# A change to a kernel

A Trainium2 kernel in Tile. Each change is traced through the code before it is run; then its result is given, and at the end why.

## The inputs

The reference program's inputs, by name, type and shape:

~~~text
x: float32 [32, 128, 2048]
cond_128: float32 [32, 128]
fside_S_0: float32 [128]
L0_cond_W0: float32 [128, 128]
L0_cond_b0: float32 [128]
L0_cond_W1: float32 [128, 128]
L0_cond_b1: float32 [128]
L0_cond_W2: float32 [128, 8]
L0_cond_b2: float32 [8]
L0_cond_weight: float32 [8, 128, 128, 1]
L0_cond_bias_k: float32 [8, 128]
L0_ffn_W: float32 [2048, 2048]
L0_ffn_bias: float32 [2048]
L0_ffn_A: float32 [16, 16, 2048]
L0_ffn_Bf: float32 [16, 2048, 16]
L0_ffn_coeffs: float32 [16]
L0_ffn_scales: float32 [16]
L1_cond_weight: float32 [128, 32, 9]
L1_cond_c_weight: float32 [128, 128]
L1_ffn_up: float32 [16, 128, 512]
L1_ffn_down: float32 [16, 512, 128]
L1_ffn_perm: int32 [2048]
~~~

## The kernel

This version passes the check below.

~~~python
from contextlib import ExitStack
import concourse.bass as bass
import concourse.tile as tile
from concourse import mybir
from concourse.masks import make_identity
from concourse._compat import with_exitstack
FP = mybir.dt.float32
I32 = mybir.dt.int32
AF = mybir.ActivationFunctionType
ALU = mybir.AluOpType
AX = mybir.AxisListType
PSUM = bass.MemoryType.PSUM
DRAM = bass.MemoryType.DRAM
P = 128
B = 32
L = 2048
QW = 512
KEXP = 8
GR = 4
GC = 32
TAPS = 9
NPH = 4
NK = 4
NM = QW // NK
NQ = QW // 2
NCH = L // P
NH = 16
MC = 4
GB = 4
NG = B // GB
GT = GB * P
SLOTS = 26
SMALLS = (
    ("cond", B), ("W0", P), ("b0", 1), ("W1", P), ("b1", 1), ("W2", KEXP), ("b2", KEXP),
    ("bias_k", KEXP), ("cw", GR * P), ("fside", GR),
)
ROUNDS = ("P1", "P2", "P6", "P7", "P5", "P3", "P4")
PAIRS = {
    "P1": (1, 2, 3), "P2": (0, 1, 2), "P6": (0, 1, 2, 3), "P7": (0, 1, 2, 3),
    "P5": (0, 1, 2, 3), "P3": (0, 1, 2, 3), "P4": (0,),
}
ENDS = ("P1", "P4")
@with_exitstack
def adaln_ffn_kernel(
    ctx: ExitStack,
    tc: tile.TileContext,
    x: bass.AP,
    xT: bass.AP,
    smalls: bass.AP,
    mixT: bass.AP,
    WT: bass.AP,
    fbias: bass.AP,
    A: bass.AP,
    BfT: bass.AP,
    coeffs: bass.AP,
    toep: bass.AP,
    ffw: bass.AP,
    perm: bass.AP,
    out: bass.AP,
):
    nc = tc.nc
    dram = ctx.enter_context(tc.tile_pool(name="dram", bufs=1, space=DRAM))
    const = ctx.enter_context(tc.tile_pool(name="const", bufs=1))
    agp = ctx.enter_context(tc.tile_pool(name="agp", bufs=2))
    big = ctx.enter_context(tc.tile_pool(name="big", bufs=SLOTS))
    psum = ctx.enter_context(tc.tile_pool(name="psum", bufs=1, space=PSUM))
    banks = [psum.tile([P, QW], FP, name=f"bank{i}", tag=f"bank{i}") for i in range(8)]
    def slot(name, shape=(P, L)):
        return big.tile(list(shape), FP, name=name, tag="s")
    def bank():
        return banks.pop(0)
    def done(*ps):
        banks.extend(ps)
    def halves(t):
        return [t[:, r * NQ : (r + 1) * NQ] for r in range(2)]
    def scratch(name, shape=(P, L)):
        return dram.tile(list(shape), FP, name=name, tag=name)
    hx_d = [scratch(f"hx_d{g}", (L, 2, GT)) for g in range(NG)]
    wb_d = {
        (kh, oh, kc): scratch(f"wb_d{kh}{oh}{kc}")
        for kh in range(2) for oh in range(2) for kc in range(4)
    }
    t2_d = {kc: scratch(f"t2_d{kc}") for kc in range(4)}
    w1_d = scratch("w1_d", (1, L))
    red_d = scratch("red_d", (P, L // GC))
    tw_d = scratch("tw_d")
    te_d = scratch("te_d", (P, KEXP * P))
    ag_d = [scratch(f"ag_d{i}") for i in range(B // NCH)]
    part_d = {
        (n, g): scratch(f"{n}_d{g}")
        for n in ("s2", "p1", "u1", "u2", "u3", "c00", "c01", "c10", "c11")
        for g in range(NG)
    }
    mix = const.tile([P, KEXP, P], FP, name="mix", tag="mix")
    att_bc = const.tile([P, B * KEXP], FP, name="att_bc", tag="att_bc")
    aggb = const.tile([P, B], FP, name="aggb", tag="aggb")
    ctxb = const.tile([P, GR, B], FP, name="ctxb", tag="ctxb")
    ctx34 = const.tile([P, GR, B], FP, name="ctx34", tag="ctx34")
    pos = const.tile([P, NH], I32, name="pos", tag="pos")
    row = const.tile([P, NH], I32, name="row", tag="row")
    orow = const.tile([P, NG, NH], I32, name="orow", tag="orow")
    wsc = const.tile([P, 2], FP, name="wsc", tag="wsc")
    cs = const.tile([P, 4], FP, name="cs", tag="cs")
    a_sb = [slot(f"a_sb{h}", (P, 4, 2, 2, P)) for h in range(2)]
    bf_sb = [slot(f"bf_sb{h}", (P, 2, 2, QW)) for h in range(2)]
    def a_load(h, k0, k1):
        nc.sync.dma_start(
            a_sb[h][:, k0:k1].rearrange("p k c t i -> p (k c t i)"),
            A[:, (4 * h + k0) * QW : (4 * h + k1) * QW],
        )
    def a_scale(h, k0, k1):
        for c in range(2):
            cols = a_sb[h][:, k0:k1, c]
            nc.vector.tensor_scalar(cols, cols, wsc[:, c : c + 1], None, ALU.mult)
    def b_load(h, q, o0=0, n=QW, eng=nc.sync):
        eng.dma_start(bf_sb[h][:, q, :, o0 : o0 + n], BfT[:, 2 * h + q, :, o0 : o0 + n])
    def warm_up():
        t = slot("warm", (P, QW))
        nc.vector.memset(t, 0.0)
        pw = bank()
        for n in (QW, QW, NQ):
            nc.tensor.matmul(pw[:, 0:n], lhsT=t[:, 0:P], rhs=t[:, 0:n], start=True, stop=True)
        done(pw)
    wsum = slot("wsum", (P, 2, 2, QW))
    def w_load(kh, oh, kc):
        t = slot(f"w_{kh}{oh}{kc}", (P, 2, 2, QW))
        nc.sync.dma_start(t.rearrange("p k o c -> p (k o c)"), WT[kh, oh, kc])
        return t
    def w_store(k, t):
        nc.gpsimd.dma_start(wb_d[k], t.rearrange("p k o c -> p (k o c)"))
    def w_make(k, t, between=lambda: None):
        kh, oh, kc = k
        for oi in range(2):
            for ki in range(2):
                pw = bank()
                n = QW // 2 if k == (0, 0, 0) and oi == 0 else QW
                for o0 in range(0, QW, n):
                    for c in range(2):
                        nc.tensor.matmul(
                            pw[:, o0 : o0 + n], lhsT=a_sb[kh][:, kc, c, ki],
                            rhs=bf_sb[oh][:, oi, c, o0 : o0 + n], start=(c == 0), stop=(c == 1),
                        )
                nc.vector.tensor_tensor(t[:, ki, oi], pw, t[:, ki, oi], ALU.add)
                done(pw)
                between()
        w_store(k, t)
    def a_combine(kh, tt):
        s = slot(f"sa_{kh}", (P, 4, 4, P))
        x11, x12, x21, x22 = (a_sb[kh][:, :, c, ki] for ki in range(2) for c in range(2))
        tt(s[:, 0], x21, x22, ALU.add)
        tt(s[:, 1], s[:, 0], x11, ALU.subtract)
        tt(s[:, 2], x11, x21, ALU.subtract)
        tt(s[:, 3], x12, s[:, 1], ALU.subtract)
        return {
            "P1": x11, "P2": x12, "P3": s[:, 3], "P4": x22,
            "P5": s[:, 0], "P6": s[:, 1], "P7": s[:, 2],
        }
    def b_combine(oh, tt):
        t = slot(f"tb_{oh}", (P, 4, QW))
        b11, b12, b21, b22 = (bf_sb[oh][:, oi, c] for c in range(2) for oi in range(2))
        parts = [
            (t[:, 0], b12, b11), (t[:, 1], b22, t[:, 0]), (t[:, 2], b22, b12), (t[:, 3], b21, t[:, 1])
        ]
        def part():
            if parts:
                tt(*parts.pop(0), ALU.subtract)
        return part, {
            "P1": b11, "P2": b21, "P3": b22, "P4": t[:, 3],
            "P5": t[:, 0], "P6": t[:, 1], "P7": t[:, 2],
        }
    def w_make_two(ks, ts, sa, tb):
        pxs, pys, pzs = ([bank() for _ in ks] for _ in range(3))
        def product(n, ps, first, last, ki, oi):
            for (_, _, kc), p, t in zip(ks, ps, ts):
                nc.tensor.matmul(
                    p, lhsT=sa[n][:, kc], rhs=tb[n], start=first, stop=last, skip_group_check=True
                )
                nc.vector.tensor_tensor(t[:, ki, oi], p, t[:, ki, oi], ALU.add)
        product("P1", pxs, True, False, 0, 0)
        product("P2", pzs, True, True, 0, 0)
        done(*pzs)
        product("P6", pxs, False, False, 0, 1)
        product("P5", pys, True, False, 1, 1)
        product("P7", pxs, False, False, 1, 1)
        product("P3", pys, False, True, 0, 1)
        done(*pys)
        product("P4", pxs, False, True, 1, 0)
        done(*pxs)
        for k, t in zip(ks, ts):
            w_store(k, t)
    def row_sums(oh, t):
        for ki in range(2):
            nc.vector.tensor_tensor(wsum[:, oh], wsum[:, oh], t[:, ki], ALU.add)
    def inner_weights(name, ts, between=lambda kc: None):
        t1, t2, t4 = (slot(f"{name}_t{k}", (P, 4, QW)) for k in (1, 2, 4))
        tt = nc.gpsimd.tensor_tensor
        for kc, t in enumerate(ts):
            between(kc)
            b11, b12, b21, b22 = (t[:, ki, oi] for ki in range(2) for oi in range(2))
            tt(t1[:, kc], b12, b11, ALU.subtract)
            tt(t2[:, kc], b22, t1[:, kc], ALU.subtract)
            tt(t4[:, kc], b21, t2[:, kc], ALU.subtract)
        for t in ts:
            tt(t[:, 0, 1], t[:, 1, 1], t[:, 0, 1], ALU.subtract)
        return {
            "t4": t4,
            "P1": [t[:, 0, 0] for t in ts], "P2": [t[:, 1, 0] for t in ts],
            "P3": [t[:, 1, 1] for t in ts], "P7": [t[:, 0, 1] for t in ts],
            "P4": [t4[:, kc] for kc in range(4)], "P5": [t1[:, kc] for kc in range(4)],
            "P6": [t2[:, kc] for kc in range(4)],
        }
    def x_load(g, tp, kh):
        t = slot(f"xt_{g}{tp}{kh}", (P, 2, 2, QW))
        nc.sync.dma_start(t.rearrange("p k s c -> p (k s c)"), xT[g, tp, kh])
        return t
    def part_load(n, g, shape=(P, 2, 2, QW)):
        t = slot(f"{n}_{g}", shape)
        nc.sync.dma_start(t.rearrange("p k s c -> p (k s c)"), part_d[n, g])
        return t
    def part_store(n, g, t, eng=nc.gpsimd):
        eng.dma_start(part_d[n, g], t.rearrange("p k s c -> p (k s c)"))
    def pieces(out, a, b, op):
        for i in range(2):
            for j in range(2):
                nc.gpsimd.tensor_tensor(out[:, i, j], a[:, i, j], b[:, i, j], op)
    def x_loads(r, g):
        return {
            "P1": lambda: [x_load(g, 0, 0)],
            "P2": lambda: [x_load(g, 0, 1)],
            "P6": lambda: [x_load(g, 1, 0), x_load(g, 1, 1), x_load(g, 0, 0)],
            "P7": lambda: [x_load(g, 0, 0), x_load(g, 1, 0)],
            "P5": lambda: [x_load(g, 1, 0), x_load(g, 1, 1)],
            "P4": lambda: [x_load(g, 1, 1)],
            "P3": lambda: [x_load(g, 0, 1), part_load("s2", g)],
        }[r]()
    def x_combine(r, g, ts):
        a = ts[0]
        tt = nc.gpsimd.tensor_tensor
        if r == "P6":
            b, a, c = ts
            pieces(b, b, a, ALU.add)
            pieces(a, b, c, ALU.subtract)
            part_store("s2", g, a)
        if r in ("P7", "P5", "P3"):
            pieces(a, a, ts[1], ALU.add if r == "P5" else ALU.subtract)
        xa[steps.index((r, g))] = a
        s = slot(f"s_{r}{g}", (P, 4, QW))
        a11, a12, a21, a22 = a[:, 0, 0], a[:, 1, 0], a[:, 0, 1], a[:, 1, 1]
        tt(s[:, 0], a21, a22, ALU.add)
        tt(s[:, 1], s[:, 0], a11, ALU.subtract)
        tt(s[:, 2], a11, a21, ALU.subtract)
        tt(s[:, 3], a12, s[:, 1], ALU.subtract)
        return {
            "P1": a11, "P2": a12, "P3": s[:, 3], "P4": a22,
            "P5": s[:, 0], "P6": s[:, 1], "P7": s[:, 2],
        }
    xa = {}
    ADDED = {
        "P1": [(None, "p1")],
        "P2": [("p1", "c00")],
        "P6": [("p1", "u1")],
        "P7": [("u1", "u2")],
        "P5": [("u1", "u3"), ("u2", "c11")],
        "P4": [("u2", "c10")],
        "P3": [("u3", "c01")],
    }
    def multiply(r, g, lhs, rhs, olds, between):
        px, py, pz = bank(), bank(), bank()
        accs = olds if olds[0] is not None else [slot(f"m_{r}{g}", (P, 2, 2, QW))]
        fresh = set()
        def add(si, oi, ps):
            for acc in accs:
                to = acc[:, si, oi]
                if olds[0] is not None or (si, oi) in fresh:
                    nc.vector.tensor_tensor(to, ps, to, ALU.add)
                else:
                    nc.scalar.copy(to, ps)
            fresh.add((si, oi))
        def product(k, ps, first, last):
            for kc in range(4):
                nc.tensor.matmul(
                    ps, lhsT=lhs[k][:, bass.ts(kc, P)], rhs=rhs[k][kc],
                    start=first and kc == 0, stop=last and kc == 3, skip_group_check=True,
                )
        product("P1", px, True, False)
        add(0, 0, px)
        between(0)
        product("P2", pz, True, True)
        add(0, 0, pz)
        done(pz)
        between(1)
        product("P6", px, False, False)
        add(0, 1, px)
        between(2)
        product("P5", py, True, False)
        add(1, 1, py)
        between(3)
        product("P7", px, False, False)
        add(1, 1, px)
        between(4)
        product("P3", py, False, True)
        add(0, 1, py)
        done(py)
        between(5)
        product("P4", px, False, True)
        add(1, 0, px)
        done(px)
        for (_, new), acc in zip(ADDED[r], accs):
            part_store(new, g, acc, nc.sync)
    def third_weights(name, rhs):
        others, quarters = [], []
        for i, k in enumerate(("P2", "P4")):
            t = slot(f"{name}_q{i}", (P, 4, 2, NQ))
            q = {"P1": [], "P2": [], "P3": [], "P4": [], "P5": [], "P6": [], "P7": []}
            for kc in range(2):
                (r11, r12), (r21, r22) = (halves(rhs[k][2 * h + kc]) for h in range(2))
                for n, r in zip(q, (r11, r21, r22, t[:, 3, kc], t[:, 0, kc], t[:, 1, kc], t[:, 2, kc])):
                    q[n].append(r)
                if i == 0:
                    tt = nc.gpsimd.tensor_tensor
                    tt(t[:, 0, kc], r12, r11, ALU.subtract)
                    tt(t[:, 1, kc], r22, t[:, 0, kc], ALU.subtract)
                    others.append((t[:, 2, kc], r22, r12))
                    others.append((t[:, 3, kc], r21, t[:, 1, kc]))
            quarters.append(q)
        for op in others:
            nc.gpsimd.tensor_tensor(*op, ALU.subtract)
        (r11, r12), (r21, r22) = (
            [rhs["t4"][:, 2 * h : 2 * h + 2, n * NQ : (n + 1) * NQ] for n in range(2)]
            for h in range(2)
        )
        ops = [
            (t[:, 0], r12, r11), (t[:, 1], r22, t[:, 0]), (t[:, 2], r22, r12), (t[:, 3], r21, t[:, 1])
        ]
        return quarters, ops
    def in_pair(r, g):
        return g // 2 in PAIRS[r]
    def third_inputs(i, eng):
        (x11, x12), (x21, x22) = (
            [xa[n][:, 1, :, h * NQ : (h + 1) * NQ] for h in range(2)] for n in (i, i + 1)
        )
        tt = eng.tensor_tensor
        t = slot(f"sq_{i}", (P, 4, 2, NQ))
        tt(t[:, 0], x21, x22, ALU.add)
        tt(t[:, 1], t[:, 0], x11, ALU.subtract)
        tt(t[:, 2], x11, x21, ALU.subtract)
        tt(t[:, 3], x12, t[:, 1], ALU.subtract)
        return {
            "P1": x11, "P2": x12, "P3": t[:, 3], "P4": x22,
            "P5": t[:, 0], "P6": t[:, 1], "P7": t[:, 2],
        }
    def multiply_third(r, g, lhs, rhs, olds, between, quarters, sq):
        px, py = bank(), bank()
        accs = olds if olds[0] is not None else [slot(f"m_{r}{g}", (P, 2, 2, QW))]
        fresh = set()
        if sq:
            both = [held.pop(), accs]
        def add(si, oi, ps):
            for acc in accs:
                to = acc[:, si, oi]
                if olds[0] is not None or (si, oi) in fresh:
                    nc.vector.tensor_tensor(to, ps, to, ALU.add)
                else:
                    nc.scalar.copy(to, ps)
            fresh.add((si, oi))
        def product(k, ps, first, last):
            for kc in range(4):
                nc.tensor.matmul(
                    ps, lhsT=lhs[k][:, bass.ts(kc, P)], rhs=rhs[k][kc],
                    start=first and kc == 0, stop=last and kc == 3, skip_group_check=True,
                )
        def quarter(k, to):
            if k in ("P1", "P5", "P2"):
                qs[k] = bank()
            ps = qs[{"P6": "P1", "P7": "P1", "P4": "P1", "P3": "P5"}.get(k, k)]
            first, last = k in ("P1", "P2", "P5"), k in ("P2", "P3", "P4")
            for i, out in enumerate(halves(ps)):
                for kc in range(2):
                    nc.tensor.matmul(
                        out, lhsT=sq[k][:, i, bass.ts(kc, P)], rhs=quarters[i][k][kc],
                        start=first and i == 0 and kc == 0, stop=last and i == 1 and kc == 1,
                        skip_group_check=True,
                    )
            b, h = to
            for acc in both[b]:
                part = acc[:, :, 0, h * NQ : (h + 1) * NQ]
                nc.vector.tensor_tensor(
                    part, ps.rearrange("p (s n) -> p s n", s=2), part, ALU.add
                )
            if last:
                done(ps)
        qs = {}
        turns = [
            (("P1", (0, 0)), ("P2", (0, 0))), (("P6", (0, 1)), ("P5", (1, 1))),
            (("P7", (1, 1)), ("P3", (0, 1))), (("P4", (1, 0)),),
        ]
        def turn(n, now):
            if sq and now:
                for k, to in turns[n]:
                    quarter(k, to)
        early = r not in ENDS
        product("P1", px, True, False)
        add(0, 0, px)
        between(0)
        turn(0, early)
        product("P5", py, True, False)
        add(1, 1, py)
        between(1)
        turn(1, early)
        product("P6", px, False, False)
        add(0, 1, px)
        between(2)
        turn(2, early)
        product("P3", py, False, True)
        add(0, 1, py)
        done(py)
        between(3)
        turn(3, early)
        product("P7", px, False, True)
        add(1, 1, px)
        add(1, 0, px)
        done(px)
        turn(0, not early)
        between(4)
        turn(1, not early)
        turn(2, not early)
        between(5)
        turn(3, not early)
        if not sq:
            held.append(accs)
            return
        for b, accs in enumerate(both):
            for (_, new), acc in zip(ADDED[r], accs):
                part_store(new, g - 1 + b, acc, nc.sync)
    held = []
    def outer_weights(r, kc):
        def get(d):
            t = slot(f"wo_{r}{kc}", (P, 2, 2, QW))
            nc.sync.dma_start(t.rearrange("p k o c -> p (k o c)"), d)
            return t
        def w(kh, oh):
            return wb_d[kh, oh, kc]
        srcs = {
            "P6": [w(1, 1), w(0, 1), w(0, 0)],
            "P7": [w(1, 1), w(0, 1)],
            "P5": [w(0, 1), w(0, 0)],
            "P4": [w(1, 0), t2_d[kc]],
            "P3": [w(1, 1)],
        }[r]
        ts = [get(d) for d in srcs]
        def combine():
            if len(ts) > 1:
                pieces(ts[0], ts[0], ts[1], ALU.subtract)
            if len(ts) > 2:
                pieces(ts[0], ts[0], ts[2], ALU.add)
                nc.gpsimd.dma_start(t2_d[kc], ts[0].rearrange("p k o c -> p (k o c)"))
            return ts[0]
        return combine
    ags = {}
    late, ins, pms, xgs, x1ts, va, vb, hts, open_ = {}, {}, {}, {}, {}, {}, {}, {}, {}
    def mixed_kernel(b, ks):
        if ks[0] == 0:
            ags[b] = agp.tile([P, P], FP, name=f"ags_{b}", tag="ag")
        ag = ags[b]
        for k in ks:
            att = att_bc[:, b * KEXP + k : b * KEXP + k + 1]
            if k == 0:
                nc.vector.tensor_scalar(ag, mix[:, 0], att, None, ALU.mult)
            else:
                nc.vector.scalar_tensor_tensor(ag, mix[:, k], att, ag, ALU.mult, ALU.add)
        if ks[-1] == KEXP - 1:
            nc.scalar.dma_start(ag_d[b // NCH][:, bass.ts(b % NCH, P)], ags.pop(b))
    def mix_loads(b):
        g, tp, s = b // GB, b % GB // 2, b % 2
        ag = agp.tile([P, P], FP, name=f"agl_{b}", tag="ag")
        nc.sync.dma_start(ag, ag_d[b // NCH][:, bass.ts(b % NCH, P)])
        u = slot(f"u_{b}", (P, NPH, QW))
        for oh in range(2):
            nc.sync.dma_start(
                u[:, 2 * oh : 2 * oh + 2].rearrange("p o c -> p (o c)"),
                part_d[f"c{tp}{oh}", g][:, s * 1024 : (s + 1) * 1024],
            )
        xt = slot(f"x_{b}", (P, NPH, QW))
        nc.sync.dma_start(xt.rearrange("p f n -> p (f n)"), x[b])
        ins[b] = u, xt, ag
    def mix_bias(b):
        xt = ins[b][1]
        for f in range(NPH):
            nc.gpsimd.tensor_tensor(xt[:, f], xt[:, f], late["fb"][:, f], ALU.add)
    def mix_begin(b):
        pms[b] = [bank() for f in range(NPH)]
        for f, pm in enumerate(pms[b]):
            nc.scalar.mul(pm, late["w1"][:, f], aggb[:, b : b + 1])
    def mix_work(b):
        u, xt, ag = ins.pop(b)
        c, j = divmod(b, 2)
        if j == 0:
            xgs[c] = [slot(f"xg_{c}_{i}", (P, 2, 2, QW)) for i in range(2)]
        for f, pm in enumerate(pms.pop(b)):
            nc.tensor.matmul(
                pm, lhsT=ag, rhs=u[:, f], start=False, stop=True, skip_group_check=True
            )
            nc.vector.tensor_tensor(xt[:, f], pm, xt[:, f], ALU.add)
            done(pm)
            for i in range(2):
                nc.sync.dma_start(
                    xgs[c][i][f * GC : (f + 1) * GC, :, j], xt[i * 2 * GC : (i + 1) * 2 * GC, f]
                )
    def store(c, o, h, t):
        g, j = c // 2, c % 2
        nc.sync.dma_start(
            hx_d[g][:, o, j * 2 * P : (j + 1) * 2 * P].rearrange(
                "(p h s) t -> p h s t", h=2, s=2 * NM // GC
            )[:, h],
            t.rearrange("p k s j r c -> p (k s) (j r c)"),
        )
    def rows_tile(name):
        return slot(name, (P, 2, NM // GC, 2, GR, GC))
    def rows(t, k, i, v):
        for r in range(2):
            nc.vector.transpose(
                t[:, k, :, :, 2 * i + r].rearrange("p s j c -> p j s c"),
                v[:, r].rearrange("p j (s c) -> p j s c", c=GC),
            )
    def residual_rows(c, j, h):
        if j == 0:
            x1ts[c, h] = rows_tile(f"x1t_{c}{h}")
        t = x1ts[c, h]
        for k in range(2):
            for i in range(2):
                n0 = (2 * h + k) * NM
                nc.vector.transpose(
                    t[:, k, :, j, 2 * i : 2 * i + 2].rearrange("p s r c -> p r s c"),
                    xgs[c][i][:, :, j, n0 : n0 + NM].rearrange("p r (s c) -> p r s c", c=GC),
                )
        if j == 1:
            store(c, 1, h, x1ts.pop((c, h)))
    def conv_inputs(c, i, part):
        xg = xgs[c][i].rearrange("p r j n -> p (r j) n")
        d = [xg[:, :, k * NM : (k + 1) * NM] for k in range(NK)]
        tt, stt = nc.vector.tensor_tensor, nc.vector.scalar_tensor_tensor
        low, high = xg[:, :, 0 : 2 * NM], xg[:, :, 2 * NM : 4 * NM]
        if i == 0 and part == 0:
            vb[c] = slot(f"vb_{c}", (P, 2, 2, 4 * NM))
        if part < 2:
            if part == 0:
                va[c, i] = slot(f"va_{c}{i}", (P, 4, 4 * NM))
            v = [va[c, i][:, q].rearrange("p (r m) -> p r m", r=4) for q in range(4)]
            oes = [
                vb[c][:, h].rearrange("p q (r m) -> p (q r m)", r=4).rearrange(
                    "p (r k m) -> p r (k m)", r=4, k=2
                )
                for h in (1 - i, i)
            ]
            (o0, e0), (o1, e1) = ((t[:, :, 0:NM], t[:, :, NM : 2 * NM]) for t in oes)
            if part == 0:
                stt(oes[0], low, -4.0, high, ALU.mult, ALU.add)
                tt(v[0], e0, o0, ALU.add)
                tt(oes[1], high, low, ALU.subtract)
                stt(v[2], o1, 2.0, e1, ALU.mult, ALU.add)
            else:
                tt(v[1], e0, o0, ALU.subtract)
                stt(v[3], o1, -2.0, e1, ALU.mult, ALU.add)
        else:
            v0, v5 = (vb[c][:, i, q].rearrange("p (r m) -> p r m", r=4) for q in range(2))
            stt(v0, d[1], -5.0, d[3], ALU.mult, ALU.add)
            stt(v5, d[2], -1.25, d[0], ALU.mult, ALU.add)
            w0, w5 = v0[:, :, 1:NM], v5[:, :, 0 : NM - 1]
            stt(w0, d[3][:, :, 0 : NM - 1], 4.0, w0, ALU.mult, ALU.add)
            stt(w5, d[0][:, :, 1:NM], 0.25, w5, ALU.mult, ALU.add)
    def conv_product(ps, k, i, v, first, last):
        for r, (out, rhs) in enumerate(zip(halves(ps), halves(v))):
            w = late["tw"][:, k - 1] if 1 <= k <= 4 else late["te"][:, k // 5]
            nc.tensor.matmul(
                out, lhsT=w[:, 2 * i + r], rhs=rhs,
                start=first and r == 0, stop=last and r == 1, skip_group_check=True,
            )
    def biased(out, ps, c, i, bias, scale):
        for r in range(2):
            for j in range(2):
                part = slice((2 * r + j) * NM, (2 * r + j + 1) * NM)
                b = 2 * c + j
                nc.scalar.activation(
                    out[:, part], ps[:, part], AF.Identity,
                    bias=bias[:, 2 * i + r, b : b + 1], scale=scale,
                )
    def conv_tile(n):
        return late["cv"][:, n]
    def conv_begin(c, i):
        px, py = bank(), bank()
        v = va[c, i]
        conv_product(px, 1, i, v[:, 0], True, False)
        conv_product(py, 3, i, v[:, 2], True, False)
        q, s = conv_tile(0), conv_tile(1)
        biased(q, px, c, i, ctxb, 2.0)
        nc.scalar.mul(s, py, 2.0)
        open_[c, i] = px, py, q, s
    def conv_middle(c, i):
        px, py, q, s = open_[c, i]
        v = va[c, i]
        conv_product(px, 2, i, v[:, 1], False, False)
        conv_product(py, 4, i, v[:, 3], False, True)
        r = conv_tile(2)
        biased(r, py, c, i, ctxb, 2.0)
        nc.vector.tensor_tensor(q, q, px, ALU.subtract)
        nc.vector.tensor_tensor(s, s, py, ALU.subtract)
        nc.vector.tensor_tensor(v[:, 2], px, r, ALU.add)
        done(py)
        open_[c, i] = px, q, s, r
    def conv_end(c, i):
        px, q, s, r = open_.pop((c, i))
        y = va[c, i]
        pd = bank()
        conv_product(pd, 5, i, vb[c][:, i, 1], True, True)
        conv_product(px, 0, i, vb[c][:, i, 0], False, True)
        stt = nc.vector.scalar_tensor_tensor
        nc.vector.tensor_tensor(y[:, 1], q, s, ALU.add)
        stt(q, s, 4.0, q, ALU.mult, ALU.add)
        nc.vector.tensor_tensor(y[:, 3], pd, q, ALU.add)
        biased(y[:, 0], px, c, i, ctx34, 1.0)
        done(pd, px)
        stt(y[:, 0], r, 0.25, y[:, 0], ALU.mult, ALU.add)
    def conv_rows(c, i):
        if i == 0:
            hts[c] = [rows_tile(f"ht_{c}{h}") for h in range(2)]
        y = va.pop((c, i))
        for k in (1, 2, 3, 0):
            rows(hts[c][k // 2], k % 2, i, y[:, k].rearrange("p (r j m) -> p r j m", r=2, j=2))
        if i == 1:
            for h, t in enumerate(hts.pop(c)):
                store(c, 0, h, t)
    def stage(k, f):
        for c in range(B // 2):
            n = k - (8 * c - 21)
            if -2 <= n <= 9:
                f(c, n)
    def stage_first(c, n):
        if n in (-2, 1):
            mix_loads(2 * c + (n == 1))
        if n in (-1, 2):
            mix_bias(2 * c + (n == 2))
    def stage_second(c, n):
        if n in (6, 9):
            conv_middle(c, int(n == 9))
        if n in (5, 8):
            conv_inputs(c, int(n == 8), 1)
        if n in (0, 2):
            mix_begin(2 * c + n // 2)
    def stage_third(k):
        stage(k, third_products)
        stage(k, third_rest)
    def third_products(c, n):
        if n in (5, 8):
            conv_begin(c, int(n == 8))
        if n in (6, 9):
            conv_end(c, int(n == 9))
        if n in (0, 2):
            mix_work(2 * c + n // 2)
    def third_rest(c, n):
        if n in (6, 9):
            conv_rows(c, int(n == 9))
        if n == 3:
            residual_rows(c, 0, 0)
            residual_rows(c, 0, 1)
        if n in (4, 5, 7, 8):
            conv_inputs(c, int(n > 5), 2 * (n in (5, 8)))
        if n in (4, 5):
            residual_rows(c, 1, n - 4)
        if n == 8:
            xgs.pop(c)
    ws = []
    t_ring, gl_ring = [], []
    def rings():
        for i in range(3):
            t = slot(f"t_{i}", (P, 2, 2, GT))
            t_ring.extend(t[:, j] for j in range(2))
        for i in range(2):
            t = slot(f"gl_{i}", (P, MC, GT))
            gl_ring.extend(t[:, m] for m in range(MC))
    def gather(g, h, t):
        nc.gpsimd.indirect_dma_start(
            out=t.rearrange("p k t -> p (k t)"), out_offset=None,
            in_=hx_d[g].rearrange("l k t -> l (k t)"),
            in_offset=bass.IndirectOffsetOnAxis(ap=row[:, h : h + 1], axis=0),
        )
    def gather_two(k):
        for i in range(2):
            ts[k + i] = t_ring.pop(0)
            gather(*heads[k + i], ts[k + i])
    def ffn_up(g, h, t):
        gl = [gl_ring.pop(0) for m in range(MC)]
        w = ws[h // 2][:, h % 2]
        for m in range(MC):
            pu = bank()
            nc.tensor.matmul(
                pu, lhsT=w[:, m * P : (m + 1) * P], rhs=t[:, 0], start=True, stop=True
            )
            nc.scalar.activation(gl[m], pu, AF.Gelu)
            done(pu)
        return gl
    def ffn_down(g, h, gl, t):
        pd = bank()
        w = ws[h // 2][:, h % 2]
        for m in range(MC):
            nc.tensor.matmul(
                pd, lhsT=w[:, (MC + m) * P : (MC + m + 1) * P], rhs=gl[m],
                start=(m == 0), stop=(m == MC - 1),
            )
        gl_ring.extend(gl)
        nc.vector.tensor_tensor(t[:, 1], pd, t[:, 1], ALU.add)
        done(pd)
        nc.gpsimd.indirect_dma_start(
            out=out, out_offset=bass.IndirectOffsetOnAxis(ap=orow[:, g, h : h + 1], axis=0),
            in_=t[:, 1], in_offset=None,
        )
        t_ring.append(t)
    def pair(k):
        t = slot(f"ws{k}", (P, 2, 8 * P))
        nc.sync.dma_start(t.rearrange("p h w -> p (h w)"), ffw[k])
        ws.append(t)
    def late_loads():
        late["cv"] = slot("cv", (P, NPH, QW))
        late["tw"] = slot("tw_l", (P, 4, GR, P))
        nc.sync.dma_start(late["tw"].rearrange("p k r c -> p (k r c)"), tw_d)
        late["w1"] = slot("w1", (P, NPH, QW))
        nc.sync.dma_start(late["w1"].rearrange("p f n -> p (f n)"), w1_d.to_broadcast([P, L]))
        late["fb"] = slot("fb", (P, NPH, QW))
        nc.sync.dma_start(
            late["fb"].rearrange("p f n -> p (f n)"), fbias.to_broadcast([P, L])
        )
    def small():
        sm = slot("small")
        used = [0]
        def take(rows, cols):
            used[0] += cols
            return sm[0:rows, used[0] - cols : used[0]]
        cond_s, w0, b0s, w1, b1s, w2, b2s, bk, cw, fb = (take(P, n) for _, n in SMALLS)
        nc.scalar.dma_start(sm[:, 0 : used[0]], smalls)
        nc.scalar.dma_start(pos, perm)
        nc.scalar.dma_start(mix, mixT)
        h0, h1 = take(P, B), take(P, B)
        lg, ex, att = (take(B, KEXP) for _ in range(3))
        mx, su, rs = (take(B, 1) for _ in range(3))
        adiag = take(B, B * KEXP)
        ones = take(P, P)
        nc.gpsimd.memset(ones, 1.0)
        ident = take(B, B)
        make_identity(nc, ident)
        yield
        p0 = bank()
        nc.tensor.matmul(p0[:, :B], lhsT=w0, rhs=cond_s, start=True, stop=True)
        nc.scalar.activation(h0, p0[:, :B], AF.Gelu, bias=b0s)
        done(p0)
        yield
        p1 = bank()
        nc.tensor.matmul(p1[:, :B], lhsT=w1, rhs=h0, start=True, stop=True)
        nc.scalar.activation(h1, p1[:, :B], AF.Gelu, bias=b1s)
        done(p1)
        yield
        p2 = bank()
        nc.tensor.matmul(p2[:B, :KEXP], lhsT=h1, rhs=w2, start=True, stop=True)
        nc.vector.tensor_tensor(lg, p2[:B, :KEXP], b2s[0:B], ALU.add)
        done(p2)
        nc.vector.tensor_reduce(mx, lg, AX.X, ALU.max)
        nc.vector.tensor_scalar(lg, lg, mx, None, ALU.subtract)
        nc.scalar.activation(ex, lg, AF.Exp)
        nc.vector.tensor_reduce(su, ex, AX.X, ALU.add)
        nc.vector.reciprocal(rs, su)
        nc.vector.tensor_scalar(att, ex, rs, None, ALU.mult)
        nc.vector.tensor_tensor(
            adiag.rearrange("b (c k) -> b c k", k=KEXP),
            ident.unsqueeze(2).to_broadcast([B, B, KEXP]),
            att.unsqueeze(1).to_broadcast([B, B, KEXP]),
            ALU.mult,
        )
        yield
        p3 = bank()
        nc.tensor.matmul(p3[:, : B * KEXP], lhsT=ones[0:B], rhs=adiag, start=True, stop=True)
        nc.vector.tensor_copy(att_bc, p3[:, : B * KEXP])
        done(p3)
        ab = att_bc.rearrange("p (b k) -> p b k", k=KEXP)
        nc.vector.tensor_scalar(aggb, ab[:, :, 0], bk[:, 0:1], None, ALU.mult)
        for k in range(1, KEXP):
            nc.vector.scalar_tensor_tensor(
                aggb, ab[:, :, k], bk[:, k : k + 1], aggb, ALU.mult, ALU.add
            )
        yield
        for r in range(GR):
            p4 = bank()
            nc.tensor.matmul(
                p4[:, :B], lhsT=cw[:, r * P : (r + 1) * P], rhs=cond_s, start=True, stop=True
            )
            nc.vector.tensor_scalar(ctxb[:, r], p4[:, :B], fb[:, r : r + 1], None, ALU.add)
            done(p4)
        nc.vector.tensor_scalar(ctx34, ctxb, 0.75, None, ALU.mult)
        yield
        while len(made) < 16:
            yield
        wsq = slot("wsq", (P, NPH, 16, GC))
        red, four = take(P, 4 * 16), take(GC, 4 * 4 * 16)
        col, line = take(GC, 4 * 16), take(GC, 4 * 16)
        for o in range(NPH):
            nc.vector.transpose(wsq[:, o].rearrange("p j c -> p (j c)"), wsum[:, o // 2, o % 2])
            nc.vector.tensor_reduce(red[:, o * 16 : (o + 1) * 16], wsq[:, o], AX.X, ALU.add)
        yield
        nc.scalar.dma_start(red_d, red)
        yield
        nc.scalar.dma_start(
            four.rearrange("c (g j) -> c g j", g=4), red_d.rearrange("(g c) j -> c g j", g=4)
        )
        yield
        nc.vector.tensor_reduce(col, four.rearrange("c (g j) -> c j g", g=4), AX.X, ALU.add)
        nc.vector.transpose(line, col)
        yield
        nc.scalar.dma_start(
            w1_d.rearrange("u (h j c) -> (u j) h c", h=2, c=GC),
            line.rearrange("j (h c) -> j h c", c=GC),
        )
        yield
        tw, t1 = slot("tw", (P, 4, GR, P)), slot("t1", (P, 4, GR, P))
        nc.sync.dma_start(t1[:, 0:3], toep)
        yield
        yield
        T0, T1, T2 = (t1[:, i] for i in range(3))
        stt = nc.vector.scalar_tensor_tensor
        nc.vector.tensor_tensor(tw[:, 1], T0, T2, ALU.add)
        nc.scalar.mul(tw[:, 1], tw[:, 1], -1 / 6)
        yield
        stt(tw[:, 0], T1, -1 / 6, tw[:, 1], ALU.mult, ALU.add)
        stt(tw[:, 1], T1, 1 / 6, tw[:, 1], ALU.mult, ALU.add)
        yield
        stt(tw[:, 3], T2, 4.0, T0, ALU.mult, ALU.add)
        nc.scalar.mul(tw[:, 3], tw[:, 3], 1 / 12)
        yield
        stt(tw[:, 2], T1, 1 / 6, tw[:, 3], ALU.mult, ALU.add)
        stt(tw[:, 3], T1, -1 / 6, tw[:, 3], ALU.mult, ALU.add)
        nc.sync.dma_start(tw_d, tw.rearrange("p k r c -> p (k r c)"))
        yield
        nc.scalar.mul(T0, T0, 0.25)
        nc.scalar.mul(T1, T2, 4.0)
        nc.sync.dma_start(te_d, t1[:, 0:2].rearrange("p k r c -> p (k r c)"))
        yield
        nc.vector.tensor_scalar(row, pos, 3, 9, ALU.bitwise_and, ALU.logical_shift_left)
        nc.vector.tensor_scalar(
            orow[:, 0], pos, 0x1FC, None, ALU.bitwise_and
        )
        yield
        nc.vector.tensor_scalar(orow[:, 1], pos, 9, None, ALU.logical_shift_right)
        nc.vector.tensor_tensor(row, row, orow[:, 0], ALU.add)
        yield
        nc.vector.tensor_tensor(row, row, orow[:, 1], ALU.add)
        for g in range(NG):
            nc.vector.tensor_scalar(orow[:, g], pos, g * L, None, ALU.add)
            if g % 2 == 1:
                yield
    ctx.enter_context(tc.manual_schedule())
    made = []
    blocks = [
        (kh, oh, kc) for kh, oh in ((0, 0), (0, 1), (1, 1), (1, 0)) for kc in range(4)
    ]
    steps = [(r, g) for r in ROUNDS for g in range(NG)]
    warm_up()
    nc.scalar.dma_start(cs, coeffs)
    nc.vector.tensor_tensor(wsc, cs[:, 0:2], cs[:, 2:4], ALU.mult)
    a_load(0, 0, 1)
    a_scale(0, 0, 1)
    b_load(0, 0, 0, QW // 2, nc.scalar)
    b_load(0, 0, QW // 2, QW // 2)
    b_load(0, 1)
    a_load(0, 1, 4)
    a_scale(0, 1, 4)
    wt = {k: w_load(*k) for k in blocks[0:2]}
    for q in range(2):
        b_load(1, q)
    wt[blocks[2]] = w_load(*blocks[2])
    xs = {0: [x_load(0, 0, 0)]}
    wt[blocks[3]] = w_load(*blocks[3])
    for k in blocks[4:6]:
        wt[k] = w_load(*k)
    nc.gpsimd.memset(wsum, 0.0)
    lhs, sa, tb = {}, {}, {}
    sa[0] = a_combine(0, nc.gpsimd.tensor_tensor)
    first = [wt.pop(k) for k in blocks[0:4]]
    part, tb[1] = b_combine(1, nc.vector.tensor_tensor)
    def make_first(kc):
        t = first[kc]
        if kc == 3:
            w_make(blocks[kc], t, part)
        else:
            w_make(blocks[kc], t)
        made.append(blocks[kc])
        if kc == 2:
            lhs[0] = x_combine(*steps[0], xs.pop(0))
        nc.gpsimd.tensor_tensor(wsum[:, 0, 1], wsum[:, 0, 1], t[:, 0, 1], ALU.add)
    rhs = inner_weights("P1", first, make_first)
    a_load(1, 0, 4)
    unsummed, unsummed_first = [], list(first)
    olds = {}
    chain = small()
    nxt, waiting, ts, quarter_ops = {}, {}, {}, []
    heads = [(g, h) for g in range(NG) for h in range(NH)]
    def olds_load(i):
        r, g = steps[i]
        olds[i] = [old and part_load(old, g) for old, _ in ADDED[r]]
    for i, (r, g) in enumerate(steps):
        ri = i // NG
        last_round = ri + 1 == len(ROUNDS)
        if i + 1 < len(steps):
            if i + 1 not in xs:
                xs[i + 1] = x_loads(*steps[i + 1])
            if not last_round:
                lhs[i + 1] = x_combine(*steps[i + 1], xs.pop(i + 1))
                if g == 2 * PAIRS[r][0]:
                    quarters, quarter_ops = third_weights(r, rhs)
                if in_pair(r, g) and g % 2 == 0 and g > 0 and r != "P6":
                    sq = third_inputs(i, nc.gpsimd)
        if i == 0:
            olds_load(0)
        if i + 1 < len(steps) and not last_round and i != NG - 1:
            olds_load(i + 1)
        ahead = i + 2 < len(steps) and ri > 0 and not last_round
        if ahead and steps[i + 2][0] != "P6":
            xs[i + 2] = x_loads(*steps[i + 2])
        if g == NG - (1 if ri else 2) and ri < len(ROUNDS) - 1:
            nxt = inner_weights(ROUNDS[ri + 1], [nxt[kc] for kc in range(4)])
        if ri == 0:
            ks = blocks[4 + 2 * g : 6 + 2 * g]
            if ks:
                two = [wt.pop(k) for k in ks]
                w_make_two(ks, two, sa[ks[0][0]], tb[ks[0][1]])
                made.extend(ks)
                if g == 1:
                    a_scale(1, 0, 4)
                    sa[1] = a_combine(1, nc.gpsimd.tensor_tensor)
                if g == 3:
                    part, tb[0] = b_combine(0, nc.gpsimd.tensor_tensor)
                    for _ in range(4):
                        part()
                for k, t in zip(ks, two):
                    unsummed.append((k[1], t))
                    if k[:2] == (1, 0):
                        nxt[k[2]] = t
        elif ri + 1 < len(ROUNDS):
            for k, combine in waiting.items():
                nxt[k] = combine()
            waiting = {}
            if 2 <= g < 6:
                waiting[g - 2] = outer_weights(ROUNDS[ri + 1], g - 2)
        if last_round and g == 0:
            quarters, quarter_ops = third_weights(r, rhs)
            late_loads()
        if last_round and g == 2:
            late["te"] = mix.rearrange("p (k r) c -> p k r c", k=2)
            nc.sync.dma_start(mix.rearrange("p k c -> p (k c)"), te_d)
        k0 = 3 * (g - NG)
        if last_round:
            stage(k0, stage_first)
        def between(j):
            b = (ri - 1) * (NG - 2) + g + 1 if ri > 0 else g - (NG - 2)
            if (g in range(1, NG - 1) if ri > 0 else g >= NG - 2) and b < B and j < KEXP // 2:
                mixed_kernel(b, (2 * j, 2 * j + 1))
            if ri == 0 and j == 2:
                for k in blocks[6 + 2 * g : 8 + 2 * g]:
                    wt[k] = w_load(*k)
            if j < 4 and quarter_ops:
                nc.vector.tensor_tensor(*quarter_ops.pop(0), ALU.subtract)
            if i == NG - 1 and j == 3:
                olds_load(i + 1)
            if j == 3 and ahead and steps[i + 2][0] == "P6":
                xs[i + 2] = x_loads(*steps[i + 2])
            if ri == 0 and j in (1, 3) and unsummed:
                row_sums(*unsummed.pop())
            if ri == 0 and j == 5 and unsummed_first:
                t = unsummed_first.pop(0)
                tt = nc.vector.tensor_tensor
                tt(wsum[:, 0, 0], wsum[:, 0, 0], t[:, 0, 0], ALU.add)
                tt(wsum[:, 0], wsum[:, 0], t[:, 1], ALU.add)
            if last_round:
                if j == 3 and i + 1 < len(steps):
                    lhs[i + 1] = x_combine(*steps[i + 1], xs.pop(i + 1))
                    olds_load(i + 1)
                if j == 4 and i + 2 < len(steps):
                    xs[i + 2] = x_loads(*steps[i + 2])
                if j in (2, 4):
                    stage(k0 + j // 2, stage_first)
                if j % 2:
                    stage_third(k0 + j // 2)
                else:
                    stage(k0 + j // 2, stage_second)
        if in_pair(r, g):
            multiply_third(
                r, g, lhs.pop(i), rhs, olds.pop(i), between, quarters, sq if g % 2 else None
            )
        else:
            multiply(r, g, lhs.pop(i), rhs, olds.pop(i), between)
        xa.pop(i - 1, None)
        if in_pair(r, g) and g % 2 == 0 and (g == 0 or r == "P6" or last_round):
            sq = third_inputs(i, nc.gpsimd if r in ENDS else nc.vector)
        next(chain, None)
        if i > 4:
            next(chain, None)
        if last_round and g >= 6:
            pair(g - 6)
        if last_round and g == 7:
            rings()
            gather_two(0)
        if g == NG - 1 and ri + 1 < len(ROUNDS):
            rhs = nxt
            nxt = {}
    before = None
    for k, (g, h) in enumerate(heads):
        if k % 2 == 0 and k + 2 < len(heads):
            gather_two(k + 2)
        stage(k, stage_first)
        if k % 2 == 0 and k // 2 + 2 < NH // 2:
            pair(k // 2 + 2)
        t = ts.pop(k)
        gl = ffn_up(g, h, t)
        stage(k, stage_second)
        if before is not None:
            ffn_down(*before)
        stage_third(k)
        before = (g, h, gl, t)
    ffn_down(*before)
def kernel(**inputs):
    import numpy as np
    import concourse.bacc as bacc
    from concourse.bass_utils import run_bass_kernel_spmd
    a = {k: np.asarray(v) for k, v in inputs.items()}
    order = np.arange(L).reshape(NM, NK, NPH).transpose(2, 1, 0).ravel()
    chan = np.arange(P).reshape(2, 2, GC).transpose(0, 2, 1).ravel()
    cw = a["L1_cond_weight"].reshape(GR, GC, GC, TAPS)
    toep = np.zeros((NPH, GC, 3, GR, NPH, GC), cw.dtype)
    for i in range(NPH):
        for j in range(NPH):
            for s in range(3):
                k = NPH * (s - 1) + i - j + TAPS // 2
                if 0 <= k < TAPS:
                    toep[i, :, s, :, j, :] = cw[:, :, :, k].transpose(2, 0, 1)
    A = a["L0_ffn_A"].reshape(2, P, 2, 2, 4, P)
    BfT = a["L0_ffn_Bf"].transpose(0, 2, 1).reshape(2, P, L)
    WT = a["L0_ffn_W"].T[:, order].reshape(2, 2, 4, P, 2, 2, QW)
    xT = a["x"].reshape(NG, 2, 2, P, 2, 2, 4, P)
    down = a["L1_ffn_down"].reshape(NH, MC, P, P).transpose(0, 2, 1, 3).reshape(NH, P, MC * P)
    ffw = np.concatenate([a["L1_ffn_up"], down], axis=2)
    cw1 = a["L1_cond_c_weight"].T.reshape(P, GR, 1, GC)
    smalls = {
        "cond": a["cond_128"].T,
        "W0": a["L0_cond_W0"],
        "b0": a["L0_cond_b0"],
        "W1": a["L0_cond_W1"],
        "b1": a["L0_cond_b1"],
        "W2": a["L0_cond_W2"],
        "b2": np.tile(a["L0_cond_b2"], (P, 1)),
        "bias_k": a["L0_cond_bias_k"].T[chan],
        "cw": np.tile(cw1, (1, 1, NPH, 1)),
        "fside": np.tile(a["fside_S_0"].reshape(GR, GC).T, (NPH, 1)),
    }
    laid = {
        "x": a["x"][:, chan][:, :, order],
        "xT": xT.transpose(0, 1, 4, 7, 5, 2, 6, 3).reshape(NG, 2, 2, P, L),
        "smalls": np.concatenate([smalls[n].reshape(P, w) for n, w in SMALLS], axis=1),
        "mixT": a["L0_cond_weight"][..., 0].transpose(2, 0, 1)[:, :, chan],
        "WT": WT.transpose(0, 4, 2, 3, 1, 5, 6).reshape(2, 2, 4, P, L),
        "fbias": a["L0_ffn_bias"].reshape(1, L)[:, order],
        "A": A.transpose(1, 2, 4, 0, 3, 5).reshape(P, 2 * L),
        "BfT": BfT[:, :, order].reshape(2, P, 4, QW).transpose(1, 2, 0, 3),
        "coeffs": np.concatenate(
            [np.repeat(a[f"L0_ffn_{n}"], 16).reshape(2, P).T for n in ("coeffs", "scales")], axis=1
        ),
        "toep": toep.reshape(P, 3, GR, P),
        "ffw": ffw.reshape(NH // 2, 2, P, 8 * P).transpose(0, 2, 1, 3).reshape(NH // 2, P, L),
        "perm": a["L1_ffn_perm"].reshape(NH, P).T,
    }
    nc = bacc.Bacc("TRN2", target_bir_lowering=False, num_devices=1, dynamic_dma_scratch_size=8192)
    arrays, args = {}, []
    for name, v in laid.items():
        v = np.ascontiguousarray(v)
        arrays[f"in_{name}"] = v
        args.append(
            nc.dram_tensor(f"in_{name}", v.shape, mybir.dt.from_np(v.dtype), kind="ExternalInput").ap()
        )
    args.append(nc.dram_tensor("out_0", (NG * L, GT), FP, kind="ExternalOutput").ap())
    with tile.TileContext(nc) as tc:
        adaln_ffn_kernel(tc, *args)
    r = run_bass_kernel_spmd(nc, [arrays], core_ids=[0])
    o = r.results[0]["out_0"].reshape(NG, L, GB, P)
    return np.ascontiguousarray(o.transpose(0, 2, 3, 1)).reshape(B, P, L)
~~~

## The check

Each version is built for the chip and then run in the instruction-level simulator with its race detector on. The run must end, and the outputs must be finite and agree with the reference within bounds. A version can fail by a data race, a semaphore race, a deadlock, NaN or inf, wrong values, a read of memory that it has not written, or a refusal by the build. The simulator fills memory that was never written with NaN and refuses most reads of bytes that still belong to an earlier tile. Tile gives a tile its slot at its first write; tiles of one tag take their slots in the order in which the code first writes them, while other ready work may be reordered; a deadlock over slots is found when the kernel is built.

## Change 1, to the kernel above

~~~diff
--- before.py
+++ after.py
@@ -36,8 +36,8 @@
 )
 ROUNDS = ("P1", "P2", "P6", "P7", "P5", "P3", "P4")
 PAIRS = {
-    "P1": (1, 2, 3), "P2": (0, 1, 2), "P6": (0, 1, 2, 3), "P7": (0, 1, 2, 3),
-    "P5": (0, 1, 2, 3), "P3": (0, 1, 2, 3), "P4": (0,),
+    "P1": (1, 2, 3), "P2": (0, 1, 2, 3), "P6": (0, 1, 2, 3), "P7": (0, 1, 2, 3),
+    "P5": (0, 1, 2, 3), "P3": (0, 1, 2, 3), "P4": (0, 1),
 }
 ENDS = ("P1", "P4")
 @with_exitstack
@@ -913,7 +913,7 @@
                 if g == 2 * PAIRS[r][0]:
                     quarters, quarter_ops = third_weights(r, rhs)
                 if in_pair(r, g) and g % 2 == 0 and g > 0 and r != "P6":
-                    sq = third_inputs(i, nc.gpsimd)
+                    sq = third_inputs(i, nc.vector if r == "P2" and g == NG - 2 else nc.gpsimd)
         if i == 0:
             olds_load(0)
         if i + 1 < len(steps) and not last_round and i != NG - 1:
~~~

### Trace

1. The diff, in order.
 - `PAIRS["P2"]` gains pair 3, so steps i=14,15 use `multiply_third`, `held`, `sq_14` and longer-lived `P2_q0/q1`.
 - `PAIRS["P4"]` gains pair 1, so last-round g=2,3 (i=50,51) do the same with `sq_50`, `P4_q0/q1`, quarter banks and tag `s` (26 slots).
 - `third_inputs` for P2, g=6 moves to `nc.vector`.

2. Is the vector form legal? All operands are fp32 SBUF tiles starting at partition 0. `xa[14]` and `xa[15]` are set by `x_combine` before the call. Legal, with its inputs written.

3. Does P2's pair 3 overflow the slots? At g=6, before the multiply, the live tiles are rhs 7, quarters 2, nxt 4, two x tiles, two `s_` tiles, sq 1 and olds 2, making 20. Loading three P6 inputs at j=3 gives 23. At g=7, after `x_combine(16)`, `olds_load(16)` and `inner_weights`, the count is rhs 7, quarters 2, nxt 7, xa14, xa15, s15, sq, two olds, xa16, s16 and olds16, making 25. By j=3 the early turns have retired sq, xa14 and rhs t1/t2/t4, leaving 20, plus 3 is 23. The chain's `tw`, `t1` and `small` ended by i=11. It fits.

4. P2's data: `olds[14]` loads `p1`, `held` keeps it, g=7 pops it, and `part_store(new, g - 1 + b, ...)` writes c00 for 6 and 7. Both stores go where `mix_loads` reads.

5. Banks for P4, g=3. The stage number is n = k+21 for c=0 and k+13 for c=1, with k=-15,-14,-13. At j=4, `mix_begin(2)` takes 4 beside the P1 quarter bank (5); P5 raises it to 6 and P3 returns one. At j=5, `conv_begin(0,1)` adds 2, making 7 of 8. `banks.pop(0)` never meets an empty list.

6. `mix_begin` seeds a bank from ScalarE and `mix_work` then multiplies with `start=False`. The Trainium skill's PSUM page says such a matmul adds only where the written bit is set. Do quarter products leave holes? Each writes both halves after one start, so all 512 columns are set. Closed.

7. Slots for P4. At the end of g=2 the live tiles are:
 - rhs 7, `P4_q0/q1` 2 (now needed at g=3), and cv/tw_l/w1/fb 4: 13.
 - `xg_0_0`, `xg_0_1`, `vb_0`, `va_00`: 17. The two `x1t` tiles have been stored at n=4 and 5.
 - xa50 and olds50 (held), xa51, s51, olds51, xs52 (loaded at j=4), and `sq_50`: 24.

8. At g=3, `stage(k0, stage_first)` has c=1 at n=-2, so `mix_loads(2)` writes `u_2` and `x_2`: 26 of 26. At j=1, c=0 has n=6: `conv_end(0,0)`, then `conv_rows(0,0)` creates `ht_00` and `ht_01`. Their first writes are `nc.vector.transpose`, k=1 into `ht_00` and k=2 into `ht_01`. `va_00` is their source, read until k=0, so it cannot free first. The demand is 28.

9. Can another engine free a slot while VectorE waits? P4 is in `ENDS`, so no quarter has run. On the printed order `add(0, 1, px)` is a VectorE add behind the transpose. TensorE can issue P6 and P3, but P7 on px needs that add's read, and the quarters follow P7. Thus xa50, sq, the quarters and both olds stay. `u_2/x_2` wait for j=5 work, `xg_0` for VectorE `conv_inputs`, `vb_0` for `conv_end(0,1)`, and rhs for g=4 to 7. xs52 becomes xa52 and is used at g=4. Every holder is blocked.

10. Is the count consistent with the passing code? There, g=3 lacks q0, q1, sq, xa50 and olds50: 28-5=23, which fits. In P6 g=7 the same count reaches 27 at `inner_weights`, but that writer is GpSimd and the multiply on TensorE and VectorE proceeds and frees slots. At P4 j=5 the `xg_1` tiles exceed 26, but a DMA writes them while VectorE goes on to free `xg_0`. Only the new case blocks the engine that must release.

11. Could reordering rescue it? Pulling the later adds ahead of the transpose would, but the kernel enters `tc.manual_schedule()`, so the written order per engine is the reading taken; that is the residual doubt.

12. Ranking: the P2 part and the vector move hold up. Pair 1 of P4 asks for slots 27 and 28 from VectorE while VectorE's own later work holds all 26. The forecast is a slot deadlock found at build.

Verdict before the run: it deadlocks (chance of passing: 8 in 100).

### Result

The version deadlocked.

~~~text
DeadlockException: Deadlock detected!
Tile ht_01_4667 (needed by I-4670, InstStreamTranspose from kernel.py::521) is waiting for a slot of tag 's' of pool 'big' (bufs=26); all of that tag's slots are held by P4_q0_4347, P4_q1_4352, P4_t1_4265, P4_t2_4266, P4_t4_4267, cv_4357, fb_4362, ht_00_4666, s_P43_4575, sq_50_4621, tw_l_4358, u2_2_4473, u2_3_4580, u_2_4628, va_00_4583, vb_0_4582, w1_4360, wo_P40_3902, wo_P41_3961, wo_P42_4062, wo_P43_4121, x_2_4631, xg_0_1_4434, xt_211_4408, xt_311_4491, xt_411_4599.
If the tiles on a line above must be live at the same time, raise bufs= for their tag or give some of them another tag.
  line 1084, in kernel: with tile.TileContext(nc) as tc:
~~~

## Trying a fix

Steps 8 and 9 found it, one high: `xg_0_0` is absent from the 26 holders, so `ht_01_4667` is 27th. Pair 1 in `PAIRS["P4"]` sets it off. `xt_411_4599` is loaded early; deferring it, `s_P44` and `olds[52]` supplies slots there and for `va_01`.

~~~diff
--- before.py
+++ after.py
@@ -907,5 +907,5 @@
         last_round = ri + 1 == len(ROUNDS)
         if i + 1 < len(steps):
-            if i + 1 not in xs:
+            if i + 1 not in xs and not (last_round and g == 3):
                 xs[i + 1] = x_loads(*steps[i + 1])
             if not last_round:
@@ -977,8 +977,8 @@
                 tt(wsum[:, 0], wsum[:, 0], t[:, 1], ALU.add)
             if last_round:
-                if j == 3 and i + 1 < len(steps):
+                if j == 3 and g != 3 and i + 1 < len(steps):
                     lhs[i + 1] = x_combine(*steps[i + 1], xs.pop(i + 1))
                     olds_load(i + 1)
-                if j == 4 and i + 2 < len(steps):
+                if j == 4 and g not in (2, 3) and i + 2 < len(steps):
                     xs[i + 2] = x_loads(*steps[i + 2])
                 if j in (2, 4):
@@ -988,4 +988,8 @@
                 else:
                     stage(k0 + j // 2, stage_second)
+                if j == 5 and g == 3:
+                    xs[i + 1] = x_loads(*steps[i + 1])
+                    lhs[i + 1] = x_combine(*steps[i + 1], xs.pop(i + 1))
+                    olds_load(i + 1)
         if in_pair(r, g):
             multiply_third(
~~~

`ht_01` becomes tile 26; the rows free `va_00`, and `va_01` takes 26 again. P7 and turn 0 free `s_P43` and `xa[50]`, which `xg_1_0` and `xg_1_1` replace. The deferred tiles follow `u_2`, `x_2` and `xg_0_1`, whose releases need none of them. Step 52 loads input 53 at its top. The margin is zero twice, so passing is likely rather than certain. Chance of passing: 80 in 100.

The patched version passed the check.

The run confirms that both pairs build and agree with the reference in simulation; the patched version was not run on a chip. The patch cures the fault and keeps the whole change. It gives up the early loading of inputs 52 and 53, and it writes `s_P44` and `olds[52]` at j=5 of step 51 in place of j=3.

## Why change 1 failed

The deciding rule, that a slot goes out at a tile's first write, is stated under "The check". Under `tc.manual_schedule()`, a first write waiting on VectorE also holds back every later VectorE instruction, so the slot that it waits for must come free without any of those. `conv_rows` stands in the first kernel too. There step 51 carries no quarter tiles, `sq_50`, `xa[50]` or held accumulator, and demand at `ht_01` is 22 of 26.

On a chip. The build stops while the instructions are being ordered, so no program exists and nothing reaches a chip.

The trace in hindsight. The outcome and cause were right; steps 8 and 9 decided it. Step 7 "17" and "24" are 16 and 23: `xg_0_0` has its last reads at n=5 and is absent from the message. Step 8 "26 of 26" is 25 and "The demand is 28" is 27. Step 9 "`xg_0` for VectorE `conv_inputs`" holds only for `xg_0_1`. Step 10 "28-5=23" is 27-5=22, and its "the `xg_1` tiles exceed 26" does not hold in the first kernel, where `xg_1_1` is tile 26. Step 12 "slots 27 and 28" is slot 27 alone: `ht_00` got its slot and only `ht_01` waits. The failure settles step 11's doubt about reordering. The patched version keeps both added pairs and the `nc.vector` call, which settles steps 2 to 6 for the check.

To carry over. When a change makes tiles live into a later step, count the tag's slots at each first write in that step, and where the count exceeds `bufs`, check whether every holder's release waits, directly or through another engine, on work that the writing engine runs later. Drop tiles whose last read has passed before counting.
